# Gated decayed cross-attention followed by a SwiGLU and GELU feed-forward network

A Trainium2 kernel in raw Bass, and a series of changes to it. Each change is traced through the code, then its result is given.

The kernel handles 16 batches with one instruction stream per engine, ordered by explicit semaphores whose counts grow with the batch number. A prologue runs the attention part of batch 0 and most of that of batch 1; the main loop then runs the feed-forward part of batch `i` while it starts the attention of batch `i + LEAD`. Batch 1 borrows buffers that the feed-forward part uses later (`y_out`, `h_f`, `gelu_f`, `stage` and the `ps_f` banks), which `early(j)` selects. The tensor engine does transposes and products into `ps_a` and `ps_f`, the scalar engine activations, the vector engine norms, scans and residue splits, and gpsimd masks, token copies, `residual` from batch 1 on, weight loads and stores. `s_resid` counts three steps per batch towards the attention output plus input in `x1`, and a general path reruns the feed-forward part if `compare` finds that the weights held in `wgt` differ from `w_cols`.

## The inputs

The reference program's inputs, by name, type and shape:

~~~text
x: float32 [16, 256, 256]
ctx_1024: float32 [16, 256, 256]
L0_xattn_ifgate_w: float32 [16, 768]
L0_xattn_ifgate_b: float32 [16]
L0_xattn_outnorm_w: float32 [256]
L0_ffn_w1_w: float32 [1024, 256]
L0_ffn_w1_s: float32 [1024]
L0_ffn_w2_w: float32 [1024, 256]
L0_ffn_w2_s: float32 [1024]
L0_ffn_h1_w: float32 [1024, 1024]
L0_ffn_h1_s: float32 [1024]
L0_ffn_h2_w: float32 [1024, 1024]
L0_ffn_h2_s: float32 [1024]
L0_ffn_w3_w: float32 [256, 1024]
L0_ffn_w3_s: float32 [256]
~~~

## The kernel

This version passes the check below. Parts that the changes do not touch are left out, as marked.

~~~python
from contextlib import ExitStack
import numpy as np
import concourse.bass as bass
from concourse import mybir
ALU = mybir.AluOpType
ACT = mybir.ActivationFunctionType
AX = mybir.AxisListType
F32 = mybir.dt.float32
F32R = mybir.dt.float32r
BF16 = mybir.dt.bfloat16
I32 = mybir.dt.int32
P = 128
BATCH, SEQ, DIM = 16, 256, 256
HEADS, DH = 8, 32
HID = 1024
TILES = SEQ // P
CH = DIM // P
KH = HID // P
ROWGRP = P // DH
DV = DH + 1
CAP = 15.0
SCORE_SCALE = float(1.0 / np.sqrt(DH))
BACKEND_EPS, RMS_EPS, LN_EPS = 5e-05, 1e-06, 1e-05
MASKED = 1e30
RSQRT_SEED = 0x5F3759DF
UNIT = 1024
# ... lines 27 to 31 left out
UNITS = UNIT_W3 + KH * DIM // UNIT
COLS = UNITS * UNIT
LOADS = ((0, 2), (0, 2), (1, 2), (1, 2), (1, 1), (1, 3), (2, 4), (2, 4), (3, 2))
LAYERS = 4
GELU = 4
STAGE = 4
COMPARE = COLS // BATCH
ROW_G, ROW_FLOOR, ROW_CHUNK = 0, 32, 64
ROWS = ROW_CHUNK + HEADS
GATE_COLS = ROW_FLOOR + HEADS
RSQRT_STEPS = 11
NORM_STEPS = TILES + 2 + RSQRT_STEPS
MIX_STEPS = 7 + RSQRT_STEPS
SCAN_STEPS = 6
RESIDUAL_STEPS = 3
LAST_BANKS = (2, 3)
LEAD = 2
def build(nc, x, ctx_tok, ctx_t, gate_w, gate_b, outnorm_w, w_cols, scales, w3_s, out):
    with ExitStack() as stack:
        def sb(name, shape, dt=F32):
            return stack.enter_context(nc.sbuf_tensor(name, shape, dt))
        def sem(name):
            return stack.enter_context(nc.semaphore(name))
        x1_kept = nc.dram_tensor("x1_kept", [BATCH, P, TILES, DIM], F32, kind="Internal").ap()
        m_rows = nc.dram_tensor("m_rows", [HEADS, SEQ], F32, kind="Internal").ap()
# ... lines 57 to 109 left out
        ps_f = [stack.enter_context(nc.psum_tensor(f"ps_f{n}", [P, 2, SEQ], F32)) for n in range(4)]
        ps_a = [stack.enter_context(nc.psum_tensor(f"ps_a{n}", [P, 512], F32)) for n in range(4)]
# ... lines 112 to 166 left out
        s_z2lo = sem("s_z2lo")
        s_x1f = sem("s_x1f")
        s_ab = sem("s_ab")
        s_silu = sem("s_silu")
# ... lines 171 to 181 left out
        def early(j):
            return isinstance(j, int) and j == 1
        def tokens(j):
            return y_out[:] if early(j) else x_in[:]
        def keys(j):
            return h_f[:] if early(j) else ctxT[:]
        def normed(j):
            return gelu_f[:, 0:CH] if early(j) else zT[:]
        def maxima(j):
            return stage[:, 0:HEADS * SEQ].rearrange("p (h t) -> p h t", h=HEADS) if early(j) else m_all[:]
        def bank(j, n):
            return ps_f[n][:].rearrange("p a t -> p (a t)") if early(j) else ps_a[n][:]
        def x1_ready(j):
            return RESIDUAL_STEPS * (j + 1)
        def reuse(eng, semaphore, value):
            if not (isinstance(value, int) and value == 0):
                eng.wait_ge(semaphore, value)
        ORDER = [u for n in range(N_W1) for u in (UNIT_W1 + n, UNIT_W2 + n)] + list(range(UNIT_H1, UNITS))
        PER_SLOT = [len(range(n, UNITS, STAGE)) for n in range(STAGE)]
        def weights_in(eng, layer):
            eng.wait_ge(s_wgt[layer], 16 * sum(n == layer for n, _ in LOADS))
        def unit_landed(i, u):
            q = ORDER.index(u)
            return s_unit[q % STAGE], 16 * (PER_SLOT[q % STAGE] * i + q // STAGE + 1)
        def if_general(eng, path):
            eng.wait_ge(s_general, 1)
            with eng.If(eng.value_load(general[0:1, 0:1]) != 0):
                with eng.Fori(0, BATCH) as i:
                    path(i)
        block = stack.enter_context(nc.Block())
        def landed(j, semaphore, its_own):
            return (its_own, 16) if early(j) else (semaphore, 16 if isinstance(j, int) and j == 0 else 16 * j)
        def last_in_place(j):
            return j if not isinstance(j, int) or j > LEAD else (0, 0, 1)[j]
        def load_x(eng, j):
            reuse(eng, s_xres, last_in_place(j))
            eng.sem_inc(s_alone, 1)
            eng.dma_start(tokens(j), x[bass.ds(j, 1)].rearrange("b p t d -> (b p) t d"))\
               .then_inc(landed(j, s_xin, s_xin_early)[0], 16)
        def shift(eng, j, t):
            part = maxima(j)[:, :, t * P:(t + 1) * P]
            g = cols[:, t, ROW_G:ROW_G + HEADS].rearrange("p (h o) -> p h o", o=1).to_broadcast([P, HEADS, P])
            return eng.tensor_tensor(part, part, g, ALU.subtract)
        def residual(eng, j):
            eng.wait_ge(s_mix, MIX_STEPS * (j + 1))
            rr = rms[:, 3].rearrange("p (h o) -> p h o", o=1).to_broadcast([P, TILES * HEADS, DH])
            eng.tensor_tensor(h_att[:], h_att[:], rr, ALU.mult).then_inc(s_resid, 1)
            eng.wait_ge(s_resid, RESIDUAL_STEPS * j + 1)
            for t in range(TILES):
                h = h_att[:, t * HEADS:(t + 1) * HEADS].rearrange("p h d -> p (h d)")
                last = eng.tensor_tensor(h, h, gain_b[:], ALU.mult)
            last.then_inc(s_resid, 1)
            eng.wait_ge(s_resid, RESIDUAL_STEPS * j + 2)
            reuse(eng, s_x1f, j)
            eng.sem_inc(s_alone, 1)
            reuse(eng, s_x1kept, 16 * j)
            eng.sem_inc(s_alone, 1)
            eng.tensor_tensor(x1[:].rearrange("p t d -> p (t d)"), h_att[:].rearrange("p h d -> p (h d)"),
                               x_res[:].rearrange("p t d -> p (t d)"), ALU.add).then_inc(s_resid, 1)
        def load_ctxT(eng, j):
            reuse(eng, s_qk, last_in_place(j))
            eng.sem_inc(s_alone, 1)
            eng.dma_start(keys(j), ctx_t[bass.ds(j, 1)].rearrange("b p c t -> (b p) c t"))\
               .then_inc(landed(j, s_ctxT, s_ctxT_early)[0], 16)
        def load_v(eng, j):
            reuse(eng, s_pv, TILES * j)
            eng.sem_inc(s_alone, 1)
            eng.dma_start(v_aug[:], ctx_tok[bass.ds(j, 1)].rearrange("b p t h d -> (b p) t h d")).then_inc(s_v, 16)
        def spread_max(eng, j):
            eng.wait_ge(s_scan, SCAN_STEPS * j + 3)
            eng.sem_inc(s_alone, 1)
            reuse(eng, s_exp, ROWGRP * last_in_place(j))
            eng.sem_inc(s_alone, 1)
            reuse(eng, s_mall, 16 * j)
            eng.sem_inc(s_alone, 1)
            eng.dma_start(m_rows, m_row[:]).then_inc(s_mst, 16)
            eng.wait_ge(s_mst, 16 * j + 16)
            eng.sem_inc(s_alone, 1)
            eng.dma_start(maxima(j), m_rows.rearrange("(o h) t -> o h t", o=1).to_broadcast([P, HEADS, SEQ])).then_inc(s_mall, 16)
        def keep_x1(eng, j):
            eng.wait_ge(s_resid, x1_ready(j))
            eng.sem_inc(s_alone, 1)
            eng.dma_start(x1_kept[bass.ds(j, 1)].rearrange("b p t d -> (b p) t d"), x1[:]).then_inc(s_x1kept, 16)
        def load_raw(eng, i):
            reuse(eng, s_inexact, i)
            eng.sem_inc(s_alone, 1)
            eng.dma_start(raw, w_cols[:, bass.ds(i * COMPARE, COMPARE)]).then_inc(s_raw, 16)
        @block.sync
        def _(sp):
# ... lines 271 to 274 left out
            sp.dma_start(gb_in[ROW_FLOOR:ROW_FLOOR + HEADS], gate_b[1]).then_inc(s_const, 16)
            sp.dma_start(gain_b[:], outnorm_w.to_broadcast([P, DIM])).then_inc(s_const, 16)
            load_ctxT(sp, 0)
            load_x(sp, 1)
            load_ctxT(sp, 1)
            load_v(sp, 0)
            sp.dma_start(scl[:], scales).then_inc(s_layer_const, 16)
            sp.dma_start(w3s_b[:], w3_s.to_broadcast([P, DIM])).then_inc(s_layer_const, 16)
            load_x(sp, 2)
            spread_max(sp, 0)
# ... lines 285 to 302 left out
            sp.wait_ge(s_mst, 16 * BATCH)
            sp.wait_ge(s_x1kept, 16 * BATCH)
            def general_path(i):
                g = BATCH + i
                sp.wait_ge(s_x1f, g)
                sp.sem_inc(s_alone, 1)
                sp.wait_ge(s_z2, g)
                sp.sem_inc(s_alone, 1)
                sp.dma_start(x1[:], x1_kept[bass.ds(i, 1)].rearrange("b p t d -> (b p) t d")).then_inc(s_x1in, 16)
                for q, u in enumerate(ORDER):
                    if q < STAGE:
# ... lines 314 to 316 left out
                    else:
                        sp.wait_ge(s_mm, 2 * KH * g + q - 2 * STAGE + 1)
                    sp.sem_inc(s_alone, 1)
                    sp.dma_start(stage[:, q % STAGE * UNIT:(q % STAGE + 1) * UNIT], w_cols[:, u * UNIT:(u + 1) * UNIT])\
                      .then_inc(s_unit[q % STAGE], 16)
            if_general(sp, general_path)
        @block.gpsimd
        def _(pool):
            pool.memset(gb_in[:], 0.0).then_inc(s_gb0, 1)
            pool.memset(ident[:], 0.0).then_inc(s_ident, 1)
            pool.memset(head_mask[:], SCORE_SCALE).then_inc(s_ident, 1)
            pool.wait_ge(s_ident, 2)
            pool.affine_select(out=ident[:], in_=ident[:], compare_op=ALU.not_equal, fill=1.0, base=0,
                               pattern=[[-1, P]], channel_multiplier=1).then_inc(s_ident, 1)
            pool.affine_select(out=head_mask[:], in_=head_mask[:], compare_op=ALU.is_ge, fill=0.0, base=0,
                               pattern=[[0, CH], [-DH, ROWGRP], [0, DV]], channel_multiplier=1).then_inc(s_ident, 1)
            pool.wait_ge(s_ident, 4)
            pool.affine_select(out=head_mask[:], in_=head_mask[:], compare_op=ALU.is_ge, fill=0.0, base=DH - 1,
                               pattern=[[0, CH], [DH, ROWGRP], [0, DV]], channel_multiplier=-1).then_inc(s_ident, 1)
            def mask_future(j, t):
                part = maxima(j)[:, :, t * P:(t + 1) * P]
                pool.affine_select(out=part, in_=part, compare_op=ALU.is_ge, fill=MASKED, base=0,
                                   pattern=[[0, HEADS], [1, P]], channel_multiplier=-1).then_inc(s_mask, 1)
            def mask_decay(j):
                for t in range(TILES):
                    pool.wait_ge(s_decay_early, TILES * j + t + 1)
                    mask_future(j, t)
            def decay_exponents(j):
                pool.wait_ge(s_mall, 16 * j + 16)
                pool.sem_inc(s_alone, 1)
                pool.wait_ge(s_cols, j + 1)
                pool.sem_inc(s_alone, 1)
                for t in range(TILES):
                    shift(pool, j, t).then_inc(s_decay, 1)
                    pool.wait_ge(s_decay, TILES * (j - LEAD) + t + 1)
                    pool.sem_inc(s_alone, 1)
                    mask_future(j, t)
            def weigh_keys(j):
                pool.wait_ge(s_ecols, j + 1)
                pool.wait_ge(s_v, 16 * j + 16)
                reuse(pool, s_st, j)
                w = e_cols[:, 0, 1, :].rearrange("p (h o) -> p h o", o=1).to_broadcast([P, HEADS, DH])
                pool.tensor_tensor(k_wt[:], v_aug[:, 0, :, 0:DH], w, ALU.mult).then_inc(s_kwt, 1)
            def keep_tokens(j):
                pool.wait_ge(s_z, j + 1)
                reuse(pool, s_resid, x1_ready(j - 1) if not isinstance(j, int) or j else 0)
                pool.sem_inc(s_alone, 1)
                pool.tensor_copy(x_res[:], tokens(j)).then_inc(s_xres, 1)
            def keep_residual(i):
                pool.sem_inc(s_alone, 1)
                pool.tensor_copy(x1_ffn[:], x1[:]).then_inc(s_x1f, 1)
            def store(i, b):
                pool.wait_ge(s_y, TILES * i + TILES)
                pool.sem_inc(s_alone, 1)
                pool.dma_start(out[bass.ds(b, 1)].rearrange("b p t d -> (b p) t d"), y_out[:]).then_inc(s_out, 16)
                pool.wait_ge(s_out, 16 * i + 16)
                pool.sem_inc(s_alone, 1)
            def batch(i, ahead, start):
                pool.wait_ge(s_resid, x1_ready(i))
                keep_residual(i)
                if ahead:
                    residual(pool, i + 1)
                if start:
                    keep_tokens(i + LEAD)
                    decay_exponents(i + LEAD)
                    weigh_keys(i + LEAD)
                store(i, i)
            pool.memset(ones[:], 1.0).then_inc(s_ident, 1)
            def load_weights(loads):
                for n in loads:
                    layer, units = LOADS[n]
                    start = sum(u for _, u in LOADS[:n]) * UNIT
                    part = slice(start, start + units * UNIT)
                    pool.dma_start(wgt[:, part], w_cols[:, part]).then_inc(s_wgt[layer], 16)
            load_weights((0, 1))
            keep_tokens(0)
            load_weights((2, 3))
            pool.wait_ge(s_mall, 16)
            load_weights((4,))
            mask_decay(0)
            load_weights((5,))
            weigh_keys(0)
            pool.wait_ge(s_mall, 32)
            load_weights((6,))
            mask_decay(1)
            weigh_keys(1)
            load_weights((7,))
            keep_tokens(1)
            load_weights((8,))
            with pool.Fori(0, BATCH - LEAD) as i:
                batch(i, True, True)
            batch(BATCH - 2, True, False)
            batch(BATCH - 1, False, False)
            def general_path(i):
                pool.wait_ge(s_x1in, 16 * i + 16)
                keep_residual(BATCH + i)
                store(BATCH + i, i)
            if_general(pool, general_path)
        @block.scalar
        def _(act):
            def take_zT(j):
                act.wait_ge(s_zT, j + 1)
                act.activation(normed(j).rearrange("p c t -> p (c t)"), bank(j, 0), ACT.Copy).then_inc(s_zTe, 1)
            def soft_cap(j):
                act.wait_ge(s_gate, j + 1)
                act.activation(rows[ROW_G:ROW_G + HEADS], bank(j, 1)[ROW_G:ROW_G + HEADS, 0:SEQ], ACT.Tanh,
                               bias=gb[ROW_G:ROW_G + HEADS], scale=1.0 / CAP).then_inc(s_gact, 1)
                act.activation(f_row[:], bank(j, 1)[ROW_FLOOR:ROW_FLOOR + HEADS, 0:SEQ], ACT.Tanh,
                               bias=gb[ROW_FLOOR:ROW_FLOOR + HEADS], scale=1.0 / CAP).then_inc(s_gact, 1)
            def softplus(j):
# ... lines 427 to 431 left out
            def take_cols(j):
                act.wait_ge(s_colT, j + 1)
                act.activation(cols[:].rearrange("p t r -> p (t r)"), bank(j, 1)[:, 0:TILES * ROWS], ACT.Copy).then_inc(s_cols, 1)
            def decay(j):
                act.wait_ge(s_cols, j + 1)
                reuse(act, s_num, j)
                for k, r0 in enumerate((ROW_FLOOR, ROW_CHUNK)):
                    last = act.activation(e_cols[:, :, k, :], cols[:, :, r0:r0 + HEADS], ACT.Exp)
                last.then_inc(s_ecols, 1)
                act.wait_ge(s_mask, TILES * (j + 1))
                reuse(act, s_pv, TILES * j)
                for r in range(ROWGRP):
                    d = maxima(j)[:, r:HEADS:ROWGRP, :].rearrange("p c (t q) -> p t c q", q=P)
                    act.activation(smat[:, r], d, ACT.Exp, scale=-1.0).then_inc(s_exp, 1)
            def take_near(j):
                act.wait_ge(s_pv, TILES * j + 1)
                act.activation(num[:, 0].rearrange("p h d -> p (h d)"), bank(j, 0)[:, 0:HEADS * DV], ACT.Copy).then_inc(s_near, 1)
            def take_z2T(j):
                act.wait_ge(s_z2T, j + 1)
                act.activation(z2_hi[:].rearrange("p c t -> p (c t)"), ps_a[0][:], ACT.Copy).then_inc(s_z2hi, 1)
            def silu(i, m):
                act.wait_ge(s_ab, KH * i + m + 1)
                act.activation(silu_a[:, m % 2], ps_f[m % 4][:, 0], ACT.Silu, scale=scl[:, 0, m:m + 1]).then_inc(s_silu, 1)
            def hi_1(i, m):
                act.wait_ge(s_hf, KH * i + m + 1)
                act.activation(h_hi[0][:, m], h_f[:, m % 2], ACT.Copy).then_inc(s_hi1, 1)
# ... lines 458 to 466 left out
            def batch(i, ahead, start):
                j = i + LEAD
                for m in range(KH):
                    silu(i, m)
                    if m >= 1:
                        hi_1(i, m - 1)
                    if start and m == 4:
                        take_zT(j)
                hi_1(i, KH - 1)
                if start:
                    soft_cap(j)
                    softplus(j)
                for m in range(KH):
                    gelu(i, 0, m)
                    if start and m == 5:
                        take_cols(j)
                if ahead:
                    take_z2T(i + 1)
                for m in range(KH):
                    gelu(i, 1, m)
                    if start and m == 2:
                        decay(j)
                    if start and m == 6:
                        take_near(j)
# ... lines 491 to 510 left out
            def general_path(i):
                take_z2T(BATCH + i)
                batch(BATCH + i, False, False)
            if_general(act, general_path)
        @block.vector
        def _(dve):
            count = {}
            def link(chain, base, ins):
                count[chain] = count.get(chain, 0) + 1
                ins.then_inc(chain, 1)
                dve.wait_ge(chain, base + count[chain])
# ... lines 522 to 529 left out
            def norm_stats(chain, j, src):
# ... lines 531 to 538 left out
                link(chain, base, dve.tensor_scalar(nw[:, 0, 0:TILES], mv[:, :, 1], LN_EPS, None, ALU.add))
            def norm_rsqrt(chain, j):
                rsqrt(chain, NORM_STEPS * j, nw, TILES)
                assert count[chain] == NORM_STEPS
            def norm_apply(j, src, dst, done):
                for t in range(TILES):
                    last = dve.tensor_scalar(dst[:, t], src[:, t], mv[:, t, 0:1], nw[:, 3, t:t + 1], ALU.subtract, ALU.mult)
                last.then_inc(done, 1)
                dve.wait_ge(done, j + 1)
            def norm_1_stats(j):
                dve.wait_ge(*landed(j, s_xin, s_xin_early))
                norm_stats(s_norm1, j, tokens(j))
            def norm_1_apply(j):
                reuse(dve, s_zT, j)
                norm_apply(j, tokens(j), z, s_z)
            def norm_2_stats(j):
                dve.wait_ge(s_resid, x1_ready(j))
                norm_stats(s_norm2, j, x1)
            def norm_2_apply(j):
                reuse(dve, s_z2T, j)
                norm_apply(j, x1, z2, s_z2)
            def norm_1(j):
                norm_1_stats(j)
                norm_rsqrt(s_norm1, j)
                norm_1_apply(j)
            def norm_2(j):
                norm_2_stats(j)
                norm_rsqrt(s_norm2, j)
                norm_2_apply(j)
            def scans(j):
                dve.wait_ge(s_gact, 4 * j + 4)
                n = SCAN_STEPS * j
                dve.tensor_tensor_scan(f_row[:], f_row[:], f_row[:], 0.0, ALU.add, ALU.max).then_inc(s_scan, 1)
                dve.wait_ge(s_scan, n + 1)
                g = rows[ROW_G:ROW_G + HEADS]
                dve.scalar_tensor_tensor(g, g, CAP, f_row[:], ALU.mult, ALU.add).then_inc(s_scan, 1)
                dve.wait_ge(s_scan, n + 2)
                reuse(dve, s_mst, 16 * j)
                dve.tensor_tensor_scan(m_row[:], g, g, -MASKED, ALU.max, ALU.max).then_inc(s_scan, 1)
                dve.wait_ge(s_scan, n + 3)
                c = m_row[:, P - 1:P]
                dve.tensor_tensor(rows[ROW_FLOOR:ROW_FLOOR + HEADS], f_row[:], m_row[:], ALU.subtract).then_inc(s_scan, 1)
                dve.tensor_scalar(rows[ROW_CHUNK:ROW_CHUNK + HEADS, 0:P], g[:, 0:P], c, None, ALU.subtract).then_inc(s_scan, 1)
                dve.tensor_scalar(rows[ROW_CHUNK:ROW_CHUNK + HEADS, P:SEQ], m_row[:, P:SEQ], -1.0, c, ALU.mult, ALU.add)\
                   .then_inc(s_scan, 1)
            def decay_shift(j):
                dve.wait_ge(s_mall, 16 * j + 16)
                dve.wait_ge(s_cols, j + 1)
                for t in range(TILES):
                    shift(dve, j, t).then_inc(s_decay_early, 1)
            def weigh_scores(j, groups):
                if 0 in groups:
                    dve.wait_ge(s_ecols, j + 1)
                    dve.tensor_scalar(floor[:], e_cols[:, :, 0, :], BACKEND_EPS, None, ALU.add).then_inc(s_floor, 1)
                    dve.wait_ge(s_qk, j + 1)
                for r in groups:
                    dve.wait_ge(s_exp, ROWGRP * j + r + 1)
                    s = smat[:, r].rearrange("p t c q -> p (t c q)")
                    dve.scalar_tensor_tensor(s, bank(j, r), SCORE_SCALE, s, ALU.mult, ALU.mult).then_inc(s_smat, 1)
            def take_state(j):
                dve.wait_ge(s_st, j + 1)
                dve.tensor_tensor(state[:], bank(j, 2)[:, 0:CH * ROWGRP * DV],
                                  head_mask[:].rearrange("p c h d -> p (c h d)"), ALU.mult).then_inc(s_state, 1)
            def take_far(j):
                dve.wait_ge(s_farmm, j + 1)
                u = e_cols[:, 1, 1, :].rearrange("p (h o) -> p h o", o=1).to_broadcast([P, HEADS, DV])
                dve.tensor_tensor(far[:], bank(j, 3)[:, 0:HEADS * DV].rearrange("p (h d) -> p h d", d=DV), u, ALU.mult)\
                   .then_inc(s_far, 1)
                dve.wait_ge(s_far, j + 1)
                dve.tensor_tensor(num[:, 1], bank(j, 1)[:, 0:HEADS * DV].rearrange("p (h d) -> p h d", d=DV), far[:], ALU.add)\
                   .then_inc(s_num, 1)
            def mix_divide(j):
                count[s_mix] = 0
                base = MIX_STEPS * j
                n = num[:].rearrange("p t h d -> p (t h) d")
                total = n[:, :, DH]
                dve.wait_ge(s_near, j + 1)
                dve.wait_ge(s_num, j + 1)
                dve.wait_ge(s_floor, j + 1)
                link(s_mix, base, dve.scalar_tensor_tensor(den[:, 0], total, -1.0, total, ALU.mult, ALU.max))
                link(s_mix, base, dve.scalar_tensor_tensor(den[:, 0], den[:, 0], BACKEND_EPS,
                                                           floor[:].rearrange("p t h -> p (t h)"), ALU.add, ALU.max))
                link(s_mix, base, dve.reciprocal(den[:, 1], den[:, 0]))
                per_head = den[:, 1].rearrange("p (h o) -> p h o", o=1).to_broadcast([P, TILES * HEADS, DH])
                link(s_mix, base, dve.tensor_tensor(h_att[:], n[:, :, 0:DH], per_head, ALU.mult))
            def mix_square(j):
                base = MIX_STEPS * j
                link(s_mix, base, dve.tensor_tensor(h_sq[:], h_att[:], h_att[:], ALU.mult))
                link(s_mix, base, dve.tensor_reduce(rms[:, 2], h_sq[:], AX.X, ALU.add))
                link(s_mix, base, dve.tensor_scalar(rms[:, 0], rms[:, 2], 1.0 / DH, RMS_EPS, ALU.mult, ALU.add))
            def mix_rsqrt(j):
                rsqrt(s_mix, MIX_STEPS * j, rms, TILES * HEADS)
                assert count[s_mix] == MIX_STEPS
            def take_z2T(j):
                dve.wait_ge(s_z2hi, j + 1)
                dve.tensor_tensor(z2_lo[:].rearrange("p c t -> p (c t)"), ps_a[0][:],
                                  z2_hi[:].rearrange("p c t -> p (c t)").bitcast(F32), ALU.subtract).then_inc(s_z2lo, 1)
            def swiglu(i, m):
# ... lines 637 to 640 left out
                dve.scalar_tensor_tensor(h_f[:, m % 2], ps_f[m % 4][:, 1], scl[:, 1, m:m + 1], silu_a[:, m % 2],
                                         ALU.mult, ALU.mult).then_inc(s_hf, 1)
            def lo_1(i, m):
                dve.wait_ge(s_hi1, KH * i + m + 1)
                dve.tensor_tensor(h_lo[0][:, m], h_f[:, m % 2], h_hi[0][:, m].bitcast(F32), ALU.subtract).then_inc(s_lo1, 1)
            def lo(i, layer, m):
                dve.wait_ge(s_hi, 2 * KH * i + KH * layer + m + 1)
                dve.tensor_tensor(h_lo[1 - layer][:, m], gelu_f[:, m % GELU], h_hi[1 - layer][:, m].bitcast(F32),
                                  ALU.subtract).then_inc(s_lo, 1)
            def finish(i):
                dve.wait_ge(s_x1f, i + 1)
                for t in range(TILES):
                    dve.wait_ge(s_ymm, TILES * i + t + 1)
                    dve.tensor_tensor(y_out[:, t], ps_f[LAST_BANKS[t]][:, 0], w3s_b[:], ALU.mult).then_inc(s_ysc, 1)
                for t in range(TILES):
                    dve.wait_ge(s_ysc, TILES * (i + 1) + t + 1)
                    dve.tensor_tensor(y_out[:, t], y_out[:, t], x1_ffn[:, t], ALU.add).then_inc(s_y, 1)
            def compare(i):
                for layer in range(LAYERS):
# ... lines 660 to 662 left out
                dve.scalar_tensor_tensor(marks, raw, 1.0, wgt[:, bass.ds(i * COMPARE, COMPARE)].bitcast(F32),
                                         ALU.mult, ALU.not_equal, accum_out=inexact[:, bass.ds(i, 1)]).then_inc(s_inexact, 1)
                dve.wait_ge(s_inexact, i + 1)
            def decide():
                dve.tensor_reduce(inexact_sum[:], inexact[:], AX.X, ALU.add).then_inc(s_inexact_sum, 1)
                dve.wait_ge(s_inexact_all, 1)
                dve.tensor_scalar(general[:], ps_a[0][0:1, 0:1], 0.0, None, ALU.is_gt).then_inc(s_general, 1)
            def batch(i, ahead, start, more, check=True, last=False):
                j = i + LEAD
                for m in range(KH):
                    swiglu(i, m)
                    if m >= 1:
                        lo_1(i, m - 1)
                lo_1(i, KH - 1)
                if ahead:
                    mix_divide(i + 1)
                    mix_square(i + 1)
                    mix_rsqrt(i + 1)
                for m in range(KH):
                    lo(i, 0, m)
                    if start and m == 0:
                        scans(j)
                    if ahead and m == 4:
                        norm_2_stats(i + 1)
                    if ahead and m == 5:
                        norm_rsqrt(s_norm2, i + 1)
                    if ahead and m == 6:
                        norm_2_apply(i + 1)
                if ahead:
                    take_z2T(i + 1)
                for m in range(KH):
                    lo(i, 1, m)
                    if check and m == 0:
                        compare(i)
                    if last and m == 1:
                        decide()
                    if more and m == 2:
                        norm_1_stats(j + 1)
                    if start and m in (3, 4):
                        weigh_scores(j, range(2 * (m - 3), 2 * (m - 2)))
                    if more and m == 5:
                        norm_rsqrt(s_norm1, j + 1)
                    if more and m == 6:
                        norm_1_apply(j + 1)
                    if start and m == 6:
                        take_state(j)
                    if start and m == 7:
                        take_far(j)
                finish(i)
            dve.sem_inc(s_ysc, TILES)
            dve.memset(rows[:], 0.0).then_inc(s_cleared, 1)
            dve.memset(gw[:], 0.0).then_inc(s_cleared, 1)
            dve.wait_ge(s_cleared, 2)
            dve.wait_ge(s_ident, 6)
            norm_1_stats(0)
            norm_rsqrt(s_norm1, 0)
            norm_1_apply(0)
            dve.wait_ge(s_const, 16 * 4)
            for k, r0 in enumerate((ROW_G, ROW_FLOOR)):
                w = gw_in[:, :, k * HEADS:(k + 1) * HEADS]
                dve.tensor_copy(gw[:, 0:CH, r0:r0 + HEADS], w[:, 0:CH])
                dve.tensor_tensor(gw[:, CH:2 * CH, r0:r0 + HEADS], w[:, CH:2 * CH], w[:, 2 * CH:3 * CH], ALU.add)
            dve.tensor_scalar(gb[:], gb_in[:], 1.0 / CAP, None, ALU.mult)
            dve.tensor_scalar(gain_b[:], gain_b[:], 1.0, None, ALU.add).then_inc(s_ready, 1)
            dve.wait_ge(s_ready, 1)
            norm_1(1)
            scans(0)
            norm_1(2)
            decay_shift(0)
            scans(1)
            weigh_scores(0, range(ROWGRP))
            take_state(0)
            take_far(0)
            mix_divide(0)
            decay_shift(1)
            mix_square(0)
            mix_rsqrt(0)
            residual(dve, 0)
            weigh_scores(1, range(ROWGRP))
            take_state(1)
            norm_2(0)
            take_far(1)
            take_z2T(0)
            dve.wait_ge(s_layer_const, 32)
            with dve.Fori(0, BATCH - LEAD - 1) as i:
                batch(i, True, True, True)
            batch(BATCH - LEAD - 1, True, True, False)
            batch(BATCH - 2, True, False, False)
            batch(BATCH - 1, False, False, False, last=True)
            def general_path(i):
                g = BATCH + i
                dve.wait_ge(s_x1in, 16 * i + 16)
                norm_stats(s_norm2, g, x1)
                norm_rsqrt(s_norm2, g)
                norm_2_apply(g)
                take_z2T(g)
                batch(g, False, False, False, check=False)
            if_general(dve, general_path)
        @block.tensor
        def _(pe):
            def turn(src, to, done):
                for c in range(CH):
                    for t in range(TILES):
                        col = c * SEQ + t * P
                        last = pe.transpose(to[:, col:col + P], src[:, t, c * P:(c + 1) * P], ident[:])
                last.then_inc(done, 1)
            def turn_z(j):
                pe.wait_ge(s_z, j + 1)
                if not early(j):
                    reuse(pe, s_near, j)
                turn(z, bank(j, 0), s_zT)
            def turn_z2(j):
                pe.wait_ge(s_z2, j + 1)
                turn(z2, ps_a[0][:], s_z2T)
            def gates(j):
                pe.wait_ge(s_zTe, j + 1)
                pe.wait_ge(*landed(j, s_ctxT, s_ctxT_early))
                if not early(j):
                    reuse(pe, s_num, j)
                for c in range(CH):
                    pe.matmul(bank(j, 1)[0:GATE_COLS, 0:SEQ], gw[:, CH + c], keys(j)[:, c], start=(c == 0), stop=False)
                for c in range(CH):
                    last = pe.matmul(bank(j, 1)[0:GATE_COLS, 0:SEQ], gw[:, c], normed(j)[:, c], start=False, stop=(c == CH - 1))
                last.then_inc(s_gate, 1)
            def turn_rows(j):
                pe.wait_ge(s_scan, SCAN_STEPS * j + SCAN_STEPS)
                for t in range(TILES):
                    last = pe.transpose(bank(j, 1)[:, t * ROWS:(t + 1) * ROWS], rows[:, t * P:(t + 1) * P], ident[0:ROWS, 0:ROWS])
                last.then_inc(s_colT, 1)
            def scores(j):
                pe.wait_ge(s_cols, j + 1)
                if not early(j):
                    reuse(pe, s_z2lo, j)
                for t in range(TILES):
                    for c in range(CH):
                        for r in range(ROWGRP):
                            d = slice(r * DH, (r + 1) * DH)
                            col = (t * CH + c) * P
                            last = pe.matmul(bank(j, r)[:, col:col + P], keys(j)[d, c, t * P:(t + 1) * P],
                                             normed(j)[d, c, t * P:(t + 1) * P], start=True, stop=True)
                last.then_inc(s_qk, 1)
            def make_state(j):
                pe.wait_ge(s_kwt, j + 1)
                pe.wait_ge(s_smat, ROWGRP * j + 3)
                for c in range(CH):
                    h = slice(c * ROWGRP, (c + 1) * ROWGRP)
                    last = pe.matmul(bank(j, 2)[:, c * ROWGRP * DV:(c + 1) * ROWGRP * DV], k_wt[:, h, :], v_aug[:, 0, h, :],
                                     start=True, stop=True)
                last.then_inc(s_st, 1)
            def values(j, tiles):
                pe.wait_ge(s_smat, ROWGRP * j + ROWGRP)
                pe.wait_ge(s_v, 16 * j + 16)
                for t in tiles:
                    for h in range(HEADS):
                        last = pe.matmul(bank(j, t)[:, h * DV:(h + 1) * DV], smat[:, h % ROWGRP, t, h // ROWGRP, :],
                                         v_aug[:, t, h, :], start=True, stop=True)
                    last.then_inc(s_pv, 1)
# ... lines 820 to 830 left out
            def moving(a, as_is):
                return a.bitcast(F32) if as_is else a
# ... lines 833 to 867 left out
            def hidden_layer(i, layer, as_is, after):
                for m in range(2):
                    hidden(i, layer, m, range(KH - 1), as_is)
                after(-1)
                for m in range(2):
                    hidden(i, layer, m, range(KH - 1, KH), as_is)
                    after(m)
                for m in range(2, KH):
                    hidden(i, layer, m, range(KH), as_is)
                    after(m)
            def project(i, as_is):
                per = UNIT // DIM
                def part(t, ks):
                    for k in ks:
                        if as_is and k % per == 0:
                            pe.wait_ge(*unit_landed(i - BATCH, UNIT_W3 + k // per))
                        pe.wait_ge(s_lo, 2 * KH * i + KH + max(k + 1, LAST_BANKS[t] + 5))
                        w = columns(UNIT_W3 + k // per, k % per * DIM, DIM, as_is)
                        pe.matmul(ps_f[LAST_BANKS[t]][:, 0], moving(h_hi[0][:, k, t * P:(t + 1) * P], as_is), w, start=(k == 0), stop=False)
                        last = pe.matmul(ps_f[LAST_BANKS[t]][:, 0], moving(h_lo[0][:, k, t * P:(t + 1) * P], as_is), w, start=False,
                                         stop=(k == KH - 1))
                    return last
                for t in range(TILES):
                    part(t, range(KH - 1))
                for t in range(TILES):
                    part(t, range(KH - 1, KH)).then_inc(s_ymm, 1)
            def count_inexact():
                pe.wait_ge(s_inexact_sum, 1)
                pe.matmul(ps_a[0][0:1, 0:1], inexact_sum[:], ones[:], start=True, stop=True).then_inc(s_inexact_all, 1)
            def batch(i, ahead, start, as_is=False, last=False):
                j = i + LEAD
                weights_in(pe, 0)
                pe.wait_ge(s_z2lo, i + 1)
                for m in range(KH):
                    swiglu(i, m, as_is)
                    if start and m == 2:
                        turn_z(j)
                if start:
                    gates(j)
                def after_2(m):
                    if start and m == 4:
                        turn_rows(j)
                def after_3(m):
                    if ahead and m == -1:
                        turn_z2(i + 1)
                    if start and m == 2:
                        scores(j)
                    if last and m == 3:
                        count_inexact()
                    if start and m == 6:
                        make_state(j)
                        values(j, (0,))
                    if start and m == 7:
                        values(j, (1,))
                        read_state(j)
                weights_in(pe, 1)
                hidden_layer(i, 0, as_is, after_2)
                weights_in(pe, 2)
                hidden_layer(i, 1, as_is, after_3)
                weights_in(pe, 3)
                project(i, as_is)
            def keep_clock(to, products):
                for _ in range(products):
                    pe.matmul(to[:, 0:P], ident[:], ident[:], start=True, stop=True)
            def attend(j):
                make_state(j)
                values(j, range(TILES))
                read_state(j)
            pe.wait_ge(s_ident, 6)
            pe.wait_ge(s_cleared, 2)
            turn_z(0)
            pe.wait_ge(s_ready, 1)
            gates(0)
            turn_z(1)
            turn_rows(0)
            gates(1)
            scores(0)
            keep_clock(bank(1, 3), 18)
            attend(0)
            turn_rows(1)
            scores(1)
            pe.wait_ge(s_num, 1)
            keep_clock(bank(0, 3), 16)
            attend(1)
            keep_clock(bank(0, 3), 4)
            turn_z2(0)
            keep_clock(bank(0, 3), 4)
            with pe.Fori(0, BATCH - LEAD) as i:
                batch(i, True, True)
            batch(BATCH - 2, True, False)
            batch(BATCH - 1, False, False, last=True)
            def general_path(i):
                turn_z2(BATCH + i)
                batch(BATCH + i, False, False, as_is=True)
            if_general(pe, general_path)
def kernel(x, ctx_1024, L0_xattn_ifgate_w, L0_xattn_ifgate_b, L0_xattn_outnorm_w, L0_ffn_w1_w, L0_ffn_w1_s, L0_ffn_w2_w,
           L0_ffn_w2_s, L0_ffn_h1_w, L0_ffn_h1_s, L0_ffn_h2_w, L0_ffn_h2_s, L0_ffn_w3_w, L0_ffn_w3_s):
    import concourse.bacc as bacc
    from concourse.bass_utils import run_bass_kernel_spmd
    def tok(a):
        return np.ascontiguousarray(np.asarray(a).reshape(BATCH, TILES, P, DIM).transpose(0, 2, 1, 3))
    ctx = np.asarray(ctx_1024)
    v_aug = np.ones((BATCH, P, TILES, HEADS, DV), np.float32)
    v_aug[..., 0:DH] = tok(ctx).reshape(BATCH, P, TILES, HEADS, DH)
    ctx_t = np.ascontiguousarray(ctx.reshape(BATCH, SEQ, CH, P).transpose(0, 3, 2, 1))
    def up(w):
        return np.asarray(w).reshape(N_W1, KH // N_W1, P, CH, P).transpose(0, 4, 1, 3, 2).reshape(N_W1, P, UNIT)
    def square(w):
        return np.asarray(w).reshape(KH, P, KH, P).transpose(0, 3, 2, 1).reshape(KH, P, UNIT)
    def down(w):
        n = KH * DIM // UNIT
        return np.asarray(w).reshape(DIM, n, KH // n, P).transpose(1, 3, 2, 0).reshape(n, P, UNIT)
# ... lines 980 to 992 left out
    args = {n: nc.dram_tensor(n, a.shape, F32, kind="ExternalInput").ap() for n, a in arrays.items()}
    out = nc.dram_tensor("out", (BATCH, P, TILES, DIM), F32, kind="ExternalOutput").ap()
# ... lines 995 to 998 left out
~~~

## The check

Each version is built for the chip and then run in the instruction-level simulator with its race detector on. The run must end, and the outputs must be finite and agree with the reference within bounds. A version can fail by a data race (a PSUM bank conflict among them), a semaphore race, a deadlock, NaN or inf, wrong values, a read of memory that it has not written, or a refusal by the build. The simulator fills memory that was never written with NaN and refuses most reads of bytes that still belong to an earlier tile.

## Change 1, to the kernel above

~~~diff
--- before.py
+++ after.py
@@ -725,24 +725,25 @@
             dve.tensor_scalar(gb[:], gb_in[:], 1.0 / CAP, None, ALU.mult)
             dve.tensor_scalar(gain_b[:], gain_b[:], 1.0, None, ALU.add).then_inc(s_ready, 1)
             dve.wait_ge(s_ready, 1)
-            norm_1(1)
+            norm_1_stats(1)
+            norm_rsqrt(s_norm1, 1)
             scans(0)
-            norm_1(2)
+            norm_1_apply(1)
             decay_shift(0)
-            scans(1)
             weigh_scores(0, range(ROWGRP))
             take_state(0)
+            scans(1)
             take_far(0)
             mix_divide(0)
             decay_shift(1)
             mix_square(0)
             mix_rsqrt(0)
-            residual(dve, 0)
             weigh_scores(1, range(ROWGRP))
             take_state(1)
             norm_2(0)
             take_far(1)
             take_z2T(0)
+            norm_1(2)
             dve.wait_ge(s_layer_const, 32)
             with dve.Fori(0, BATCH - LEAD - 1) as i:
                 batch(i, True, True, True)
~~~

In the vector prologue, `norm_1(1)` is split around `scans(0)`, `scans(1)` moves behind `take_state(0)`, `norm_1(2)` moves to the end, and the call `residual(dve, 0)` is taken out. Two things are to be checked: whether `mv` and `nw` hold batch 1's statistics until `norm_1_apply(1)` has read them, and whether `s_resid` reaches `x1_ready(0)` for the waits in `norm_2(0)` and `keep_tokens(1)`.

`norm_rsqrt(s_norm1, 1)` leaves its result in `nw`, and `norm_1_apply(1)` reads `mv` and `nw[:, 3]`. Between the two on the vector queue stands only `scans(0)`, whose six instructions write `f_row`, `rows` and `m_row`. Batch 1's statistics are therefore intact when they are read.

`x1_ready(0)` is 3 * (0 + 1) = 3, and each call of `residual` raises `s_resid` three times. With `residual(dve, 0)` gone, the call left is `residual(pool, i + 1)` in the gpsimd `batch`, which serves batches 1 to 15.

The Trainium skill's PSUM page calls the GpSimd queue strict FIFO. Gpsimd gets to that loop only past `keep_tokens(1)`, which waits for `s_resid >= 3` while the count is 0. The loop's first trip also opens with `pool.wait_ge(s_resid, x1_ready(i))`, again 3, ahead of `residual(pool, i + 1)`. On the vector queue `norm_2(0)` waits for the same 3, so `s_z2` stays 0 and the tensor engine parks at `turn_z2(0)`. Every producer of `s_resid` lies behind a wait on it: a deadlock.

Verdict: it deadlocks.

Result: the version deadlocked.

~~~text
DeadlockException: Deadlock detected!
simulate(): machine quiescent with 32 timeline(s) still parked — deadlock:
  core 0 I-1376: parked on SemWait { wait: SyncWait { sync_type: semaphore, id: 155, ant_name: Some("s_resid"), wait_mode: sem_ge_imm, wait_value: Some(3), wait_reg: None }, receive_overhead_ns: 7 }
  core 0 I-1378: parked on DeviceAcquire { device: Engine { engine: DVE, component: WAIT_STAGE }, role: OTHER, parts: DeviceParts { mask: 65535, mode: 0 } }
  core 0 I-1380: parked on DeviceAcquire { device: Engine { engine: DVE, component: WAIT_STAGE }, role: OTHER, parts: DeviceParts { mask: 65535, mode: 0 } }
  core 0 I-2740: parked on DeviceAcquire { device: Engine { engine: PE, component: WAIT_STAGE }, role: OTHER, parts: DeviceParts { mask: 65535, mode: 0 } }
[cut]
~~~

## Change 2, to the kernel above

~~~diff
--- before.py
+++ after.py
@@ -728,16 +728,15 @@
             norm_1(1)
             scans(0)
             norm_1(2)
+            scans(1)
             decay_shift(0)
-            scans(1)
             weigh_scores(0, range(ROWGRP))
             take_state(0)
+            decay_shift(1)
             take_far(0)
             mix_divide(0)
-            decay_shift(1)
             mix_square(0)
             mix_rsqrt(0)
-            residual(dve, 0)
             weigh_scores(1, range(ROWGRP))
             take_state(1)
             norm_2(0)
~~~

In the vector prologue, `scans(1)` moves ahead of `decay_shift(0)`, `decay_shift(1)` moves ahead of `take_far(0)`, and the call `residual(dve, 0)` is taken out. Two things are to be checked: whether `s_resid` receives the increments for batch 0 that `norm_2(0)` waits for, and whether `s_mall` and `s_cols` can reach the counts of `decay_shift(1)` before `take_far(0)` raises `s_num`.

`norm_2(0)` begins with `dve.wait_ge(s_resid, x1_ready(j))`, and `x1_ready(0)` is 3. `residual` raises `s_resid` three times per call. The prologue call for batch 0 is gone; the one left is `residual(pool, i + 1)` in the gpsimd loop, whose first trip serves batch 1. Batch 0 adds nothing, so the count is 0 when `norm_2(0)` asks for 3.

`decay_shift(1)` needs `s_mall >= 32` and `s_cols >= 2`. `spread_max(1)` starts from `s_scan >= 9` and `turn_rows(1)` from `s_scan >= 12`, both raised by `scans(1)` earlier on the vector queue. `turn_rows(1)` is issued ahead of `pe.wait_ge(s_num, 1)`, and `take_cols(1)` follows on `s_colT`. None of these counts comes from `take_far(0)`.

The circle closes on `s_resid`. Vector parks in `norm_2(0)`. Gpsimd parks in `keep_tokens(1)`, where `x1_ready(j - 1)` is also 3. `residual(pool, i + 1)` lies behind that wait and behind a second wait for 3 at the head of `batch`. `s_z2` stays 0, so `turn_z2(0)` parks as well, and the run cannot end.

Verdict: it deadlocks.

Result: the version deadlocked.

~~~text
DeadlockException: Deadlock detected!
simulate(): machine quiescent with 32 timeline(s) still parked — deadlock:
  core 0 I-1413: parked on SemWait { wait: SyncWait { sync_type: semaphore, id: 155, ant_name: Some("s_resid"), wait_mode: sem_ge_imm, wait_value: Some(3), wait_reg: None }, receive_overhead_ns: 7 }
  core 0 I-1415: parked on DeviceAcquire { device: Engine { engine: DVE, component: WAIT_STAGE }, role: OTHER, parts: DeviceParts { mask: 65535, mode: 0 } }
  core 0 I-1417: parked on DeviceAcquire { device: Engine { engine: DVE, component: WAIT_STAGE }, role: OTHER, parts: DeviceParts { mask: 65535, mode: 0 } }
  core 0 I-2740: parked on DeviceAcquire { device: Engine { engine: PE, component: WAIT_STAGE }, role: OTHER, parts: DeviceParts { mask: 65535, mode: 0 } }
[cut]
~~~

## Change 3, to the kernel above

This one passes the check and is taken as given; a later change starts from it.

~~~diff
--- before.py
+++ after.py
@@ -926,9 +926,6 @@
                 hidden_layer(i, 1, as_is, after_3)
                 weights_in(pe, 3)
                 project(i, as_is)
-            def keep_clock(to, products):
-                for _ in range(products):
-                    pe.matmul(to[:, 0:P], ident[:], ident[:], start=True, stop=True)
             def attend(j):
                 make_state(j)
                 values(j, range(TILES))
@@ -938,20 +935,15 @@
             turn_z(0)
             pe.wait_ge(s_ready, 1)
             gates(0)
+            turn_rows(0)
+            scores(0)
             turn_z(1)
-            turn_rows(0)
             gates(1)
-            scores(0)
-            keep_clock(bank(1, 3), 18)
             attend(0)
             turn_rows(1)
             scores(1)
-            pe.wait_ge(s_num, 1)
-            keep_clock(bank(0, 3), 16)
             attend(1)
-            keep_clock(bank(0, 3), 4)
             turn_z2(0)
-            keep_clock(bank(0, 3), 4)
             with pe.Fori(0, BATCH - LEAD) as i:
                 batch(i, True, True)
             batch(BATCH - 2, True, False)
~~~

## Change 4, on top of change 3

This one passes the check and is taken as given; later changes start from it.

~~~diff
--- before.py
+++ after.py
@@ -222,22 +222,6 @@
             part = maxima(j)[:, :, t * P:(t + 1) * P]
             g = cols[:, t, ROW_G:ROW_G + HEADS].rearrange("p (h o) -> p h o", o=1).to_broadcast([P, HEADS, P])
             return eng.tensor_tensor(part, part, g, ALU.subtract)
-        def residual(eng, j):
-            eng.wait_ge(s_mix, MIX_STEPS * (j + 1))
-            rr = rms[:, 3].rearrange("p (h o) -> p h o", o=1).to_broadcast([P, TILES * HEADS, DH])
-            eng.tensor_tensor(h_att[:], h_att[:], rr, ALU.mult).then_inc(s_resid, 1)
-            eng.wait_ge(s_resid, RESIDUAL_STEPS * j + 1)
-            for t in range(TILES):
-                h = h_att[:, t * HEADS:(t + 1) * HEADS].rearrange("p h d -> p (h d)")
-                last = eng.tensor_tensor(h, h, gain_b[:], ALU.mult)
-            last.then_inc(s_resid, 1)
-            eng.wait_ge(s_resid, RESIDUAL_STEPS * j + 2)
-            reuse(eng, s_x1f, j)
-            eng.sem_inc(s_alone, 1)
-            reuse(eng, s_x1kept, 16 * j)
-            eng.sem_inc(s_alone, 1)
-            eng.tensor_tensor(x1[:].rearrange("p t d -> p (t d)"), h_att[:].rearrange("p h d -> p (h d)"),
-                               x_res[:].rearrange("p t d -> p (t d)"), ALU.add).then_inc(s_resid, 1)
         def load_ctxT(eng, j):
             reuse(eng, s_qk, last_in_place(j))
             eng.sem_inc(s_alone, 1)
@@ -362,6 +346,22 @@
                 reuse(pool, s_resid, x1_ready(j - 1) if not isinstance(j, int) or j else 0)
                 pool.sem_inc(s_alone, 1)
                 pool.tensor_copy(x_res[:], tokens(j)).then_inc(s_xres, 1)
+            def residual(j):
+                pool.wait_ge(s_mix, MIX_STEPS * (j + 1))
+                rr = rms[:, 3].rearrange("p (h o) -> p h o", o=1).to_broadcast([P, TILES * HEADS, DH])
+                pool.tensor_tensor(h_att[:], h_att[:], rr, ALU.mult).then_inc(s_resid, 1)
+                pool.wait_ge(s_resid, RESIDUAL_STEPS * j + 1)
+                for t in range(TILES):
+                    h = h_att[:, t * HEADS:(t + 1) * HEADS].rearrange("p h d -> p (h d)")
+                    last = pool.tensor_tensor(h, h, gain_b[:], ALU.mult)
+                last.then_inc(s_resid, 1)
+                pool.wait_ge(s_resid, RESIDUAL_STEPS * j + 2)
+                reuse(pool, s_x1f, j)
+                pool.sem_inc(s_alone, 1)
+                reuse(pool, s_x1kept, 16 * j)
+                pool.sem_inc(s_alone, 1)
+                pool.tensor_tensor(x1[:].rearrange("p t d -> p (t d)"), h_att[:].rearrange("p h d -> p (h d)"),
+                                   x_res[:].rearrange("p t d -> p (t d)"), ALU.add).then_inc(s_resid, 1)
             def keep_residual(i):
                 pool.sem_inc(s_alone, 1)
                 pool.tensor_copy(x1_ffn[:], x1[:]).then_inc(s_x1f, 1)
@@ -375,7 +375,7 @@
                 pool.wait_ge(s_resid, x1_ready(i))
                 keep_residual(i)
                 if ahead:
-                    residual(pool, i + 1)
+                    residual(i + 1)
                 if start:
                     keep_tokens(i + LEAD)
                     decay_exponents(i + LEAD)
@@ -401,6 +401,7 @@
             mask_decay(1)
             weigh_keys(1)
             load_weights((7,))
+            residual(0)
             keep_tokens(1)
             load_weights((8,))
             with pool.Fori(0, BATCH - LEAD) as i:
@@ -728,16 +729,15 @@
             norm_1(1)
             scans(0)
             norm_1(2)
+            scans(1)
             decay_shift(0)
-            scans(1)
             weigh_scores(0, range(ROWGRP))
             take_state(0)
+            decay_shift(1)
             take_far(0)
             mix_divide(0)
-            decay_shift(1)
             mix_square(0)
             mix_rsqrt(0)
-            residual(dve, 0)
             weigh_scores(1, range(ROWGRP))
             take_state(1)
             norm_2(0)
@@ -935,10 +935,10 @@
             turn_z(0)
             pe.wait_ge(s_ready, 1)
             gates(0)
+            turn_z(1)
             turn_rows(0)
+            gates(1)
             scores(0)
-            turn_z(1)
-            gates(1)
             attend(0)
             turn_rows(1)
             scores(1)
~~~

## Change 5, on top of change 4

~~~diff
--- before.py
+++ after.py
@@ -216,8 +216,7 @@
         def load_x(eng, j):
             reuse(eng, s_xres, last_in_place(j))
             eng.sem_inc(s_alone, 1)
-            eng.dma_start(tokens(j), x[bass.ds(j, 1)].rearrange("b p t d -> (b p) t d"))\
-               .then_inc(landed(j, s_xin, s_xin_early)[0], 16)
+            eng.dma_start(tokens(j), x[bass.ds(j, 1)].rearrange("b p t d -> (b p) t d")).then_inc(s_xin, 16)
         def shift(eng, j, t):
             part = maxima(j)[:, :, t * P:(t + 1) * P]
             g = cols[:, t, ROW_G:ROW_G + HEADS].rearrange("p (h o) -> p h o", o=1).to_broadcast([P, HEADS, P])
~~~

`load_x` now increments `s_xin` for every batch, instead of the semaphore that `landed` selects. Two things are to be checked: whether each `s_xin` count that `landed` returns implies that the awaited batch's load into `x_in` has finished, and whether the semaphore on which `norm_1_stats(1)` waits through `landed` reaches 16.

`landed` returns `(s_xin, 16)` for batch 0, `(s_xin_early, 16)` for batch 1 and `(s_xin, 16 * j)` from batch 2 on. These counts leave batch 1 out of `s_xin`: batch 0 brings 16, batch 2 brings 32. Now `load_x(sp, 1)` adds 16 to `s_xin` too. Its `last_in_place(1)` is 0, so `reuse` does not wait, and the transfer fills `y_out`, not `x_in`.

`norm_1_stats(0)` waits for `s_xin >= 16` with both loads possibly in flight. The Trainium skill's page on DMA bandwidth and descriptors states that a transfer's engines finish independently, so two transfers on one semaphore mix their increments. Sixteen can come partly from batch 1's load while rows of `x_in` are missing. That is a semaphore race. Batch 2's count of 32 is likewise met by batches 0 and 1.

`norm_1_stats(1)` waits for `s_xin_early >= 16`, whose increment `load_x` has lost, so vector would park there. This second fault comes later: `norm_1_stats(0)` is ahead on the vector queue, and its wait is met first.

Verdict: it fails with a semaphore race.

Result: the version failed with a semaphore race.

~~~text
SemaphoreRace: DVE (I-1206) waits for semaphore $121 s_xin >= 16, which can be met by SP (I-53) (incremented it to 16) and also by SP (I-62) (incremented it to 32): on hardware the wait may pass after either.
~~~
